# Rebalancing per-batch work between the Vector, Pool and Scalar engines: weight splitting, residual start, layernorm statistics and expert-routing steps move in the unit schedule

A Trainium2 kernel in raw Bass, reviewed for correctness before it was run.

## The reference

~~~python
import numpy as np
import jax
import jax.numpy as jnp
def _softmax(x, axis=-1):
    return jax.nn.softmax(x, axis=axis)
def _gelu(x):
    return jax.nn.gelu(x, approximate=True)
def _silu(x):
    return jax.nn.silu(x)
def _sigmoid(x):
    return jax.nn.sigmoid(x)
def _layernorm(x, axis=-1, eps=1e-05):
    m = jnp.mean(x, axis=axis, keepdims=True)
    v = jnp.var(x, axis=axis, keepdims=True)
    return (x - m) / jnp.sqrt(v + eps)
def _scatter_add(tgt, idx, src, axis=0):
    return tgt.at[idx].add(src)
def _segment_sum(src, seg, n):
    return jax.ops.segment_sum(src, seg, n)
kernel_name = 'mk_prb_d1_jaxref_r4_1e84d6'
def setup_inputs(seed: int=0):
    np.random.seed(seed)
    _w = jnp.asarray
    def _L0_attn_setup():
        import jax, jax.numpy as jnp
        import numpy as np
        N_HEADS = 16
        HEAD_DIM = 64
        ROPE_THETA = 10000.0
        EPS = 1e-06
        def _rmsnorm(x, w):
            rms = jnp.sqrt(jnp.mean(jnp.square(x), axis=-1, keepdims=True) + EPS)
            return x / rms * w
        def _rope(x, cos, sin):
            x1, x2 = jnp.split(x, 2, axis=-1)
            return jnp.concatenate([x1 * cos - x2 * sin, x1 * sin + x2 * cos], axis=-1)
        key = jax.random.key(seed)
        ks = jax.random.split(key, 3)
        B, T, C = (2, 512, 256)
        x = jax.random.normal(ks[0], (B, T, C), dtype=jnp.float32)
        wqkv = jax.random.normal(ks[1], (3 * N_HEADS * HEAD_DIM, C), dtype=jnp.float32) * C ** (-0.5)
        wo = jax.random.normal(ks[2], (C, N_HEADS * HEAD_DIM), dtype=jnp.float32) * (N_HEADS * HEAD_DIM) ** (-0.5)
        q_norm_w = jnp.ones((HEAD_DIM,), dtype=jnp.float32)
        k_norm_w = jnp.ones((HEAD_DIM,), dtype=jnp.float32)
        return {'x': x, 'wqkv': wqkv, 'wo': wo, 'q_norm_w': q_norm_w, 'k_norm_w': k_norm_w}
    _L0_attn_in = _L0_attn_setup()
    def _L0_ffn_setup():
        import jax, jax.numpy as jnp
        import numpy as np
        B, S, H, E = (2, 2048, 256, 8)
        SCALE = 0.5
        key = jax.random.key(seed)
        k1, k2 = jax.random.split(key)
        x = jax.random.normal(k1, (B, S, H), dtype=jnp.float32)
        gate_w = jax.random.normal(k2, (E, H), dtype=jnp.float32) * 0.02
        coeff = SCALE * (1.0 + 0.05 * jnp.arange(E, dtype=jnp.float32))
        expert_w = coeff[:, None, None] * jnp.eye(H, dtype=jnp.float32)
        return {'x': x, 'gate_w': gate_w, 'expert_w': expert_w}
    _L0_ffn_in = _L0_ffn_setup()
    _d = {'L0_attn_x': _L0_attn_in['x'], 'L0_attn_wqkv': _L0_attn_in['wqkv'], 'L0_attn_wo': _L0_attn_in['wo'], 'L0_attn_q_norm_w': _L0_attn_in['q_norm_w'], 'L0_attn_k_norm_w': _L0_attn_in['k_norm_w'], 'L0_ffn_gate_w': _L0_ffn_in['gate_w'], 'L0_ffn_expert_w': _L0_ffn_in['expert_w']}
    _x0 = _d['L0_attn_x']
    _d['L0_attn_x'] = jax.random.normal(jax.random.fold_in(jax.random.key(seed), 1), (16, 512, 256), dtype=_x0.dtype)
    del _x0
    return _d
def reference(L0_attn_x, L0_attn_wqkv, L0_attn_wo, L0_attn_q_norm_w, L0_attn_k_norm_w, L0_ffn_gate_w, L0_ffn_expert_w):
    def _L0_attn_ref(x, wqkv, wo, q_norm_w, k_norm_w):
        import jax, jax.numpy as jnp
        import numpy as np
        N_HEADS = 16
        HEAD_DIM = 64
        ROPE_THETA = 10000.0
        EPS = 1e-06
        def _rmsnorm(x, w):
            rms = jnp.sqrt(jnp.mean(jnp.square(x), axis=-1, keepdims=True) + EPS)
            return x / rms * w
        def _rope(x, cos, sin):
            x1, x2 = jnp.split(x, 2, axis=-1)
            return jnp.concatenate([x1 * cos - x2 * sin, x1 * sin + x2 * cos], axis=-1)
        B, T, C = x.shape
        H, D = (N_HEADS, HEAD_DIM)
        qkv = jnp.einsum('btc,oc->bto', x, wqkv)
        q, k, v = jnp.split(qkv, 3, axis=-1)
        def to_heads(t):
            return t.reshape(B, T, H, D).transpose(0, 2, 1, 3)
        q, k, v = (to_heads(q), to_heads(k), to_heads(v))
        q = _rmsnorm(q, q_norm_w)
        k = _rmsnorm(k, k_norm_w)
        inv_freq = 1.0 / ROPE_THETA ** (jnp.arange(0, D, 2, dtype=jnp.float32) / D)
        freqs = jnp.arange(T, dtype=jnp.float32)[:, None] * inv_freq
        cos, sin = (jnp.cos(freqs), jnp.sin(freqs))
        q = _rope(q, cos, sin)
        k = _rope(k, cos, sin)
        scale = D ** (-0.5)
        attn = jnp.einsum('bhtd,bhsd->bhts', q, k) * scale
        causal = jnp.tril(jnp.ones((T, T), dtype=bool))
        attn = jnp.where(causal, attn, -jnp.inf)
        attn = jax.nn.softmax(attn.astype(jnp.float32), axis=-1).astype(q.dtype)
        out = jnp.einsum('bhts,bhsd->bhtd', attn, v)
        out = out.transpose(0, 2, 1, 3).reshape(B, T, H * D)
        return jnp.einsum('bte,ce->btc', out, wo)
    def _L0_ffn_ref(x, gate_w, expert_w):
        import jax, jax.numpy as jnp
        import numpy as np
        B, S, H, E = (2, 2048, 256, 8)
        SCALE = 0.5
        scores = jnp.einsum('bsh,eh->bse', x, gate_w)
        chosen = jnp.argmax(scores, axis=-1)
        onehot = jax.nn.one_hot(chosen, gate_w.shape[0], dtype=x.dtype)
        expert_out = jnp.einsum('bsh,efh->bsef', x, expert_w)
        return x + jnp.einsum('bsef,bse->bsf', expert_out, onehot)
    x = L0_attn_x
    xn = _layernorm(x, axis=-1)
    x = x + _L0_attn_ref(xn, L0_attn_wqkv, L0_attn_wo, L0_attn_q_norm_w, L0_attn_k_norm_w) + _L0_ffn_ref(xn, L0_ffn_gate_w, L0_ffn_expert_w)
    return x
_drawn_inputs = setup_inputs
def setup_inputs(seed=0):
    import zlib
    import numpy as np
    out = dict(_drawn_inputs(seed))
    spreads = {'L0_attn_q_norm_w': (1.0, 0.6), 'L0_attn_k_norm_w': (1.0, 0.6)}
    factors = {}
    for name, (base, spread) in spreads.items():
        noise = np.random.default_rng([zlib.crc32(name.encode()), seed]).standard_normal(out[name].shape)
        drawn = base * np.exp(spread * noise) if base else spread * noise
        out[name] = jnp.asarray(drawn.astype(out[name].dtype))
    for name, factor in factors.items():
        out[name] = (out[name] * factor).astype(out[name].dtype)
    return out
~~~

## The kernel before

This version passed the check below.

Parts that the change does not touch are left out, as marked.

~~~python
from contextlib import ExitStack
from functools import lru_cache
import numpy as np
import concourse.bass as bass
from concourse import mybir
from concourse.alu_op_type import AluOpType as ALU
ACT = mybir.ActivationFunctionType
AX = mybir.AxisListType
F32 = mybir.dt.float32
F32R = mybir.dt.float32r
BF16 = mybir.dt.bfloat16
U32 = mybir.dt.uint32
I32 = mybir.dt.int32
P = 128
HEADS = 16
D = 64
HEADS_OF_PAIR = 2
PAIRS = HEADS // HEADS_OF_PAIR
SCALE = D ** -0.5
RMS_EPS = 1e-6
LN_EPS = 1e-5
MASKED = -1e30
TERMS = ((0, 0), (0, 1), (1, 0))
ITEMS = (1, 3, 2, 0)
BANKS = 4
GROUP = 2
DEPTH = 3
LAST = (1, 1, 1, 2, 2, 2, 3, 3, 3, 4, 4, 4, 5, 5, 5)
STATS_PAIR = 4
NORM_PAIR = 5
XT_PAIR = 6
START_PAIR = 1
CHOOSE_PAIR = 7
class Seen:
    def __init__(self, eng):
        self.eng, self.n = eng, {}
# ... lines 37 to 39 left out
def block_program(nc, x, wqkv_t, wo_t, norm_w, rope_cos, rope_sin, expert_t, out):
    B, T, C = x.shape
    NT = T // P
    NC = C // P
    E = expert_t.shape[2]
    PW = 2 * D
    U = B * PAIRS
    G = B // GROUP
    GT = GROUP * NT
    NS = GT + E - 1
    assert PW == P and E == PAIRS and C == 2 * P and T == 512 and B % GROUP == 0 and GROUP == 2
    x_rows = x.rearrange("b (t p) c -> b p t c", p=P)
    out_rows = out.rearrange("b (t p) c -> b p t c", p=P)
    with ExitStack() as ctx:
        def sb(name, shape, dt=F32):
            return ctx.enter_context(nc.sbuf_tensor(name, shape, dt))
        def sem(name):
            return ctx.enter_context(nc.semaphore(name))
# ... lines 58 to 120 left out
        w_dram = nc.dram_tensor("w_dram", [E, P, 2, NC, C], F32).ap()
        x_dram = [nc.dram_tensor(f"x_dram{n}", [NS * P, C], F32).ap() for n in range(2)]
        y_dram = [nc.dram_tensor(f"y_dram{n}", [NS * P, C], F32).ap() for n in range(2)]
        ps_s = [ctx.enter_context(nc.psum_tensor(f"ps_s{i}", [P, 2, 512], F32)) for i in range(2)]
        ps_g = [ctx.enter_context(nc.psum_tensor(f"ps_g{i}", [P, 512], F32)) for i in range(BANKS)]
# ... lines 126 to 165 left out
        s_rank = sem("s_rank")
        s_rank_taken = sem("s_rank_taken")
        s_slots = sem("s_slots")
        s_tiles = sem("s_tiles")
        s_x_zero = sem("s_x_zero")
        s_zeroed = sem("s_zeroed")
        s_scattered = sem("s_scattered")
        s_xs_loaded = [sem(f"s_xs_loaded{i}") for i in range(DEPTH)]
        s_w_tile = [sem(f"s_w_tile{i}") for i in range(DEPTH)]
        s_we_loaded = [sem(f"s_we_loaded{i}") for i in range(2)]
        s_we_split = sem("s_we_split")
        s_split_hi = sem("s_split_hi")
        s_we_stored = [sem(f"s_we_stored{i}") for i in range(2)]
        s_wo_loaded = sem("s_wo_loaded")
        s_wo_split = sem("s_wo_split")
        s_xs_t = sem("s_xs_t")
        s_xs_hi = sem("s_xs_hi")
# ... lines 183 to 186 left out
        s_y_back = [sem(f"s_y_back{i}") for i in range(2)]
        s_y_last = [sem(f"s_y_last{i}") for i in range(GROUP)]
        s_y_added = sem("s_y_added")
        s_proj = sem("s_proj")
        s_proj_added = sem("s_proj_added")
        s_out_stored = [sem(f"s_out_stored{i}") for i in range(2)]
        block = ctx.enter_context(nc.Block())
        units = range(-2, U + 3)
        def live(u):
            return 0 <= u < U
        def pair_of(u):
            return u % PAIRS
        def batch_of(u):
            return u // PAIRS
        def gate_cols(u):
            return E if pair_of(u) == 0 else 0
        def tile(t):
            return slice(t * P, (t + 1) * P)
        def width(k):
            return (ITEMS[k] + 1) * P
        def turns_x(u):
            return pair_of(u) == XT_PAIR and 0 <= batch_of(u) and batch_of(u) + 1 < B
        def ranks_in(u):
            return batch_of(u) // GROUP if live(u) and u % (GROUP * PAIRS) == PAIRS - 1 else None
        def slots_in(u):
            return ranks_in(u - 1)
        @lru_cache(None)
        def sorted_tiles(u):
            found = []
            for g in range(G):
                for s in range(NS):
                    if u == (U - 6 + LAST[s] if g == G - 1 else min(U - 6, g * GROUP * PAIRS + 13 + s)):
                        found.append(g * NS + s)
            return tuple(found)
        def tiles_now(u):
            return sorted_tiles(u) if u >= U - 6 else ()
        def tiles_before(u):
            return sorted_tiles(u - 1) if u - 1 < U - 6 else ()
        def back_in(u):
            for b in range(B):
                g, half = divmod(b, GROUP)
                if u == (U + half if g == G - 1 else g * GROUP * PAIRS + (29 if g < G - 2 else 28) + 3 * half):
                    return b
            return None
        def added_in(u):
            for b in range(B):
                g, half = divmod(b, GROUP)
                if u == (U + 1 + half if g == G - 1 else min(U, g * GROUP * PAIRS + (31 if g < G - 2 else 30) + 3 * half)):
                    return b
            return None
        def projection(u):
            if not 3 <= u < U + 3:
                return None
            return divmod(u - 3, 2)
# ... lines 241 to 322 left out
        def back_sem(b):
            return (s_y_last[b % GROUP], 16 * NT) if b >= B - GROUP else (s_y_back[b % 2], NT * loads(b))
        def loads(i, of=2):
            return 16 * (i // of + 1)
        staged = (prob_t[:, :, :, :].rearrange("p a t n -> p (a t n)"), prob[:, :, :].rearrange("p h n -> p (h n)"),
                  acc[:, 0:2, :, :].rearrange("p a t c -> p (a t c)"))
        def weight_chunks():
            stop = (0, E + 3 * PW, E + PAIRS * 3 * PW // 2, E + PAIRS * 3 * PW)
            places = ((0, 0), (0, stop[1]), (0, 2 * stop[1]), (0, stop[1] + stop[2]), (1, 0), (2, 0))
            for n, (to, at) in enumerate(places):
                c, first, last = n % NC, stop[n // NC], stop[n // NC + 1]
                yield w_qkv[:, :, c, first:last], wqkv_t[:, c, first:last], staged[to][:, at:at + last - first]
        wo_raw = acc[:, 2:4, :, :].rearrange("p a t (n c) -> p (a t n) c", c=C)
        we_raw = y_back[:, :, :].rearrange("p (n k) c -> p n k c", n=2)
        @block.sync
        def _(sp):
            sp.dma_start(xin[:, :, :], x_rows[0]).then_inc(s_x_first, 16)
            for n, (dst, src, raw) in enumerate(weight_chunks()):
                if n == 2:
                    for dst, table in ((nw[:, :, :], norm_w), (t_cos[:, :, 0, :], rope_cos), (t_sin[:, :, 0, :], rope_sin)):
                        sp.dma_start(dst, table).then_inc(s_consts_pool, 16)
                sp.dma_start(raw, src).then_inc(w_loaded[n], 16)
            sp.dma_start(wo_raw, wo_t).then_inc(s_wo_loaded, 16)
            sp.wait_ge(s_x_zero, 1)
            for n in range(2):
                sp.dma_start(x_dram[n].rearrange("(s p) c -> p s c", p=P),
                             xn[:, 1, 0:1, :].to_broadcast([P, NS, C])).then_inc(s_zeroed, 16)
            for e in range(2):
                sp.dma_start(we_raw[:, e, :, :], expert_t[:, :, e, :]).then_inc(s_we_loaded[e], 16)
            def fetch(i):
                g, s = divmod(i, NS)
                if i >= DEPTH:
                    sp.wait_ge(s_xs_t, i - DEPTH + 1)
                    sp.wait_ge(s_expert, i - DEPTH + 1)
                sp.wait_ge(s_scattered, 16 * GT * (g + 1))
                sp.dma_start(x_rows_s[:, i % DEPTH, :], x_dram[g % 2][s * P:(s + 1) * P, :])\
                    .then_inc(s_xs_loaded[i % DEPTH], 16)
                sp.wait_ge(s_tiles, g + 1)
                for n in range(2):
                    sp.wait_ge(s_we_stored[n], 16 * E // 2)
                e = sp.value_load(tile_expert_i[0:1, g % 2, s:s + 1], min_val=0, max_val=E - 1)
                sp.dma_start(w_tile[:, i % DEPTH, :, :, :].rearrange("p a c n -> p (a c n)").bitcast(F32),
                             w_dram[bass.ds(e, 1), :, :, :, :].rearrange("e p a c n -> p (e a c n)"))\
                    .then_inc(s_w_tile[i % DEPTH], 16)
            def store(i):
                g, s = divmod(i, NS)
                sp.wait_ge(s_ys, i + 1)
                sp.dma_start(y_dram[g % 2][s * P:(s + 1) * P, :], y_rows_s[:, i % 2, :]).then_inc(s_y_stored[i % 2], 16)
            def unit(u):
                if 0 <= u < E:
                    sp.wait_ge(s_we_split, u + 1)
                    sp.dma_start(w_dram[u], w_tile[:, u % 2, :, :, :].bitcast(F32)).then_inc(s_we_stored[u % 2], 16)
                    if u + 2 < E:
                        sp.dma_start(we_raw[:, u % 2, :, :], expert_t[:, :, u + 2, :]).then_inc(s_we_loaded[u % 2], 16)
                b = batch_of(u)
                if live(u) and pair_of(u) == START_PAIR and b + 1 < B:
                    sp.wait_ge(s_x_free, b + 1)
                    sp.dma_start(xin[:, :, :], x_rows[b + 1]).then_inc(s_x_loaded, 16)
                if u == E + 2:
                    for i in range(DEPTH):
                        fetch(i)
                for i in sorted_tiles(u):
                    store(i)
                    if i + DEPTH < G * NS:
                        fetch(i + DEPTH)
                b = added_in(u)
                if b is not None:
                    for n, rows in enumerate(row_parts(b)):
                        sp.wait_ge(s_y_added, b + 1 + n)
                        sp.dma_start(out_rows[b][:, rows, :], acc[:, b % 4, rows, :]).then_inc(s_out_stored[b % 2], 16)
            for u in units:
                unit(u)
            for n in range(2):
                sp.wait_ge(s_out_stored[n], 16 * (B // 2 + n))
        @block.gpsimd
        def _(pool):
# ... lines 399 to 407 left out
            pool.memset(onehot_b[:, GT * E:], 0.0)
            pool.memset(xn[:, 1, 0, :], 0.0).then_inc(s_x_zero, 1)
            pool.memset(neg_half[:, :, :], -0.5)
            pool.memset(qk_sq[:, :, :, D:D + 1], D * RMS_EPS)
# ... lines 412 to 434 left out
            def row_deviations(b):
                pool.wait_ge(s_var_pool, b + 1)
                pool.tensor_tensor(ln_rstd[:, :], ln_ve[:, :], neg_half[:, 0, :], ALU.pow).then_inc(s_rstd_dve, 1)
            def rotate(u, t):
                cos, sin, rot = [y.rearrange("p (h two d) -> p h two d", two=2, d=D // 2)
                                 for y in (qk_cos[:, t % 2, :], qk_sin[:, t % 2, :], qk_rot[:, t, :])]
                pool.wait_ge(s_products, NT * u + t + 1)
                for a in range(2):
                    r = pool.tensor_tensor(rot[:, :, a, :], cos[:, :, a, :], sin[:, :, 1 - a, :], ALU.add)
                r.then_inc(s_rot, 1)
            def scale(u, ts):
                pool.wait_ge(s_sums, NT * u + ts[-1] + 1)
                pool.tensor_tensor(rms_inv[:, ts[0]:ts[-1] + 1, :], ss[:, ts[0]:ts[-1] + 1, :], neg_half[:, :, :],
                                   ALU.pow).then_inc(s_pool_self, 1)
                pool.wait_ge(s_pool_self, seen(s_pool_self))
                for t in ts:
                    rot = qk_rot[:, t, :].rearrange("p (n d) -> p n d", d=D)
                    r = pool.tensor_tensor(rot, rot, rms_inv[:, t, :].unsqueeze(2).to_broadcast([P, 4, D]), ALU.mult)
                return r
            def scatter_rows(g, ts):
                pool.wait_ge(s_slots, g + 1)
                if g == 0 and ts.start == 0:
                    pool.wait_ge(s_zeroed, 32)
                for t in ts:
                    pool.indirect_dma_start(x_dram[g % 2], bass.IndirectOffsetOnAxis(ap=slot_i[:, g % 2, t:t + 1], axis=0),
                                            xn[:, t // NT, t % NT, :], None).then_inc(s_scattered, 16)
            def gather_rows(b, ts):
                g, half = divmod(b, GROUP)
                for n in range(2):
                    pool.wait_ge(s_y_stored[n], 16 * ((NS * (g + 1) + 1 - n) // 2))
                if 1 <= b < B - GROUP:
                    pool.wait_ge(s_y_added, b)
                for t in ts:
                    at = slot_i[:, g % 2, half * NT + t:half * NT + t + 1]
                    pool.indirect_dma_start(gathered(b)[:, t, :], None, y_dram[g % 2],
                                            bass.IndirectOffsetOnAxis(ap=at, axis=0)).then_inc(back_sem(b)[0], 16)
            def unit(u):
                if live(u + 1):
                    rotate(u + 1, 2)
                    rotate(u + 1, 3)
                    scale(u + 1, (2, 3)).then_inc(s_scaled, 1)
                if live(u) and pair_of(u) == STATS_PAIR and batch_of(u) + 1 < B:
                    row_deviations(batch_of(u) + 1)
                if scatters(u):
                    scatter_rows(*scatters(u))
                for b, ts in gathers(u):
                    gather_rows(b, ts)
                if live(u + 2):
                    if live(u + 1):
                        pool.wait_ge(s_qk_t, 2 * (u + 2))
# ... lines 485 to 488 left out
            pool.wait_ge(s_consts_pool, 48)
            pool.tensor_scalar(nw[:, 0, :], nw[:, 0, :], SCALE * D, None, ALU.mult)
            for table in (t_cos, t_sin):
                r = pool.tensor_copy(table[:, :, 1, :], table[:, :, 0, :])
# ... lines 493 to 501 left out
        def _(act):
# ... lines 503 to 522 left out
            def softmax(u, k):
# ... lines 524 to 529 left out
                if u == 0 and k == 0:
                    act.wait_ge(s_w_free, 6)
                for h in range(HEADS_OF_PAIR):
                    r = act.activation(prob[:, h, prob_at(k):prob_at(k) + w], score_ps(u, k)[:, h, :], ACT.Exp,
# ... lines 534 to 542 left out
            def scale_probs(u, k):
# ... lines 544 to 548 left out
                r.then_inc(s_scaled_prob[k], 1)
            def split_weights(n):
                act.wait_ge(s_wo_loaded, 16)
                act.activation(w_out[:, 0, n, :], wo_raw[:, n, :], ACT.Copy)
                act.wait_ge(s_we_loaded[n % 2], loads(n))
                if n >= 2:
                    act.wait_ge(s_we_stored[n % 2], loads(n - 2))
                act.activation(w_tile[:, n % 2, 0, :, :], we_raw[:, n % 2, :, :], ACT.Copy).then_inc(s_split_hi, 1)
            def take_o(u):
                act.wait_ge(s_o, u + 1)
# ... lines 559 to 563 left out
            def take_ys(u, i):
                act.wait_ge(s_expert, i + 1)
                if i >= 2:
                    act.wait_ge(s_y_stored[i % 2], loads(i - 2))
                act.activation(y_rows_s[:, i % 2, :], ps_g[g_bank(u, f"ex{i}")][:, 0:C], ACT.Copy).then_inc(s_ys, 1)
            def unit(u):
                now = tiles_now(u)
                if live(u - 1):
                    take_pt(u - 1, 2, 1)
                    scale_probs(u - 1, 3)
                if live(u):
                    softmax(u, 0)
                for i in tiles_before(u):
                    take_ys(u, i)
                if live(u - 1):
                    take_pt(u - 1, 3, 0)
                if turns_x(u):
                    for i in sorted_tiles(u):
                        take_xs(u, i)
                    take_xt(batch_of(u) + 1)
                if live(u):
                    softmax(u, 1)
                for i in sorted_tiles(u)[0:2] if not turns_x(u) else ():
                    take_xs(u, i)
                if live(u):
                    softmax(u, 3)
                if u == -1:
                    high_weights(2)
                    high_weights(3)
                if live(u + 2) and not turns_x(u):
                    take_qkv(u + 2, 0)
                if live(u - 1):
# ... lines 596 to 606 left out
                if live(u):
                    if u == 0:
                        act.wait_ge(s_w_free, 4)
                    take_pt(u, 1, 0)
                    softmax(u, 2)
# ... lines 612 to 621 left out
                if u == -1:
                    high_weights(4)
                    high_weights(5)
                if live(u + 2):
                    take_qkv(u + 2, 2)
                    take_qkv(u + 2, 3)
                if 0 <= u < E:
                    split_weights(u)
                if live(u):
                    take_pt(u, 2, 0)
            def high_weights(n):
                dst, src, raw = tuple(weight_chunks())[n]
                act.wait_ge(w_loaded[n], 16)
                act.activation(dst[:, 0, :], raw, ACT.Copy).then_inc(s_w_hi, 1)
# ... lines 636 to 641 left out
        def _(pe):
# ... lines 643 to 648 left out
            def product(ps, lhs, rhs, parts):
                for c in parts:
                    for a, b in TERMS:
                        r = pe.matmul(ps, lhs(a, c), rhs(b, c), start=(c == parts[0] and (a, b) == TERMS[0]),
                                      stop=(c == parts[-1] and (a, b) == TERMS[-1]))
                return r
            def transpose_xn(b):
                pe.wait_ge(s_xn_pe, b + 1)
                for c in range(NC):
                    ps = bank(xt_bank(b, c), (s_xt_lo, NC * b + c + 1))
# ... lines 659 to 661 left out
            def qkv(u, t):
# ... lines 663 to 666 left out
                if u in (1, PAIRS // 2) and t == 0:
                    pe.wait_ge(s_w_free, 4 if u == 1 else 6)
                n = NT * u + t
                product(bank(qkv_bank(u, t), (s_products, n + 1))[:, 0:gate + 3 * PW], lambda a, c: xn_t[:, a, c, tile(t)],
                        lambda w, c: w_qkv[:, w, c, at:at + gate + 3 * PW], range(NC)).then_inc(s_qkv, 1)
            def transpose_xs(u, i):
                pe.wait_ge(s_xs_loaded[i % DEPTH], loads(i, DEPTH))
                ps = bank(g_bank(u, f"xs{i}"), (s_xs_lo, i + 1))
                for c in range(NC):
                    r = pe.transpose(ps[:, tile(c)], x_rows_s[:, i % DEPTH, tile(c)], ident[:, :])
                r.then_inc(s_xs_t, 1)
            def expert(u, i):
                pe.wait_ge(s_xs_lo, i + 1)
                pe.wait_ge(s_w_tile[i % DEPTH], loads(i, DEPTH))
                product(bank(g_bank(u, f"ex{i}"), (s_ys, i + 1))[:, 0:C], lambda a, c: x_cols_s[:, i % DEPTH, a, c, :],
                        lambda w, c: w_tile[:, i % DEPTH, w, c, :], range(NC)).then_inc(s_expert, 1)
            def ranks(u):
                g, n = ranks_in(u), (GT + 1) * E
                pe.wait_ge(s_onehot, GROUP * (g + 1))
                ps = bank(g_bank(u, "rank"), (s_rank_taken, g + 1))
                pe.matmul(ps[:, 0:n], tri_b[:, :], onehot_b[:, :], start=True, stop=False, skip_group_check=True)
# ... lines 688 to 691 left out
            def project(u):
                group, half = projection(u)
                pe.wait_ge(s_o_lo, 2 * group + 2)
                pe.wait_ge(s_wo_split, pair_of(2 * group) + 2)
                ps = bank(g_bank(u, "proj"), (s_proj_added, u - 2))
                for t in (2 * half, 2 * half + 1):
# ... lines 698 to 707 left out
            def scores(u):
# ... lines 709 to 712 left out
                bank(g_bank(u, "s"), (s_prob[0], u + 1))
                def mask(h, k, half, first):
                    ident_h, mask_h = (ident_b, mask_b) if h == half else (ident_x, mask_x)
                    rows, at = slice(h * D, (h + 1) * D), ITEMS[k] * P
# ... lines 717 to 772 left out
            def unit(u):
# ... lines 774 to 798 left out
                if projection(u):
                    project(u)
                if ranks_in(u) is not None:
                    ranks(u)
                for i in now[1:3]:
# ... lines 804 to 816 left out
            transpose_xn(0)
            pe.wait_ge(s_w_free, 2)
            for u in units:
                unit(u)
        @block.vector
        def _(dve):
            seen = Seen(dve)
            def own(r):
                r.then_inc(s_dve_self, 1)
                dve.wait_ge(s_dve_self, seen(s_dve_self))
            def row_stats(b):
                if b >= 1:
                    dve.wait_ge(s_x_loaded, 16 * b)
                for t in range(NT):
                    r = dve.bn_stats(ln_stat[:, t, :], xin[:, t, :])
                own(r)
                for t in range(NT):
                    r = dve.bn_aggr(ln_mv[:, t, :], ln_stat[:, t, :])
                own(r)
                dve.tensor_scalar(ln_ve[:, :], ln_mv[:, :, 1], LN_EPS, None, ALU.add).then_inc(s_var_pool, 1)
            def normalise_x(b):
                dve.wait_ge(s_rstd_dve, b + 1)
                if b == 1:
                    dve.wait_ge(s_zeroed, 32)
                if b >= GROUP:
                    dve.wait_ge(s_scattered, 16 * GT * (b // GROUP))
                for t in range(NT):
                    r = dve.tensor_scalar(xn[:, b % GROUP, t, :], xin[:, t, :], ln_mv[:, t, 0:1], ln_rstd[:, t:t + 1],
                                          ALU.subtract, ALU.mult)
                r.then_inc(s_xn_pe, 1)
            def take_xt(b):
                for c in range(NC):
                    dve.wait_ge(s_xt_hi, NC * b + c + 1)
                    dve.tensor_tensor(xn_t[:, 1, c, :], ps_g[xt_bank(b, c)][:, :],
                                      xn_t[:, 0, c, :].bitcast(F32), ALU.subtract).then_inc(s_xt_lo, 1)
            def start_rows(b):
                if b >= 4:
                    dve.wait_ge(s_out_stored[b % 2], loads(b - 4))
                dve.tensor_tensor(acc[:, b % 4, :, :], xin[:, :, :], xn[:, b % GROUP, :, :], ALU.add).then_inc(s_x_free, 1)
            def choose(b):
                dve.wait_ge(s_gate, NT * (b + 1))
                for t in range(NT):
                    r = dve.max(top[:, t, :], scores_g[:, t, :])
                own(r)
                for t in range(NT):
                    r = dve.max_index(top_i[:, t, :], top[:, t, :], scores_g[:, t, :])
                own(r)
                own(dve.tensor_copy(chosen[:, :], top_i[:, :, 0]))
                at = b % GROUP * NT
                for t in range(NT):
                    r = dve.tensor_scalar(onehot[:, at + t, :], tile_no[:, 0:E], chosen[:, t:t + 1], None, ALU.is_equal)
                own(r)
                dve.tensor_copy(onehot_b[:, at * E:(at + NT) * E], onehot[:, at:at + NT, :].rearrange("p t e -> p (t e)"))\
                    .then_inc(s_onehot, 1)
            def take_rank(u):
                g = ranks_in(u)
                dve.wait_ge(s_rank, g + 1)
                dve.tensor_copy(rank[:, :, :].rearrange("p t e -> p (t e)"), ps_g[g_bank(u, "rank")][:, 0:(GT + 1) * E])\
                    .then_inc(s_rank_taken, 1)
            def find_slots(g):
                dve.wait_ge(s_rank_taken, g + 1)
                own(dve.tensor_tensor(filled[:, :, :], rank[:, GT, :].unsqueeze(2).to_broadcast([P, E, GT]),
                                      thresholds[:, :].unsqueeze(1).to_broadcast([P, E, GT]), ALU.is_gt))
                own(dve.tensor_reduce(tiles_of_e[:, :], filled[:, :, :], AX.X, ALU.add))
                own(dve.tensor_tensor(earlier[:, :, :], before[:, :, :], tiles_of_e[:, :].unsqueeze(1).to_broadcast([P, E, E]),
                                      ALU.mult))
                own(dve.tensor_reduce(first_tile[:, :], earlier[:, :, :], AX.X, ALU.add))
                own(dve.scalar_tensor_tensor(slot_of_e[:, :, :], first_tile[:, :].unsqueeze(1).to_broadcast([P, GT, E]),
                                             float(P), rank[:, 0:GT, :], ALU.mult, ALU.add))
                own(dve.tensor_tensor(slot_of_e[:, :, :], slot_of_e[:, :, :], onehot[:, :, :], ALU.mult))
                own(dve.tensor_reduce(slot[:, :], slot_of_e[:, :, :], AX.X, ALU.add))
                dve.tensor_copy(slot_i[:, g % 2, :], slot[:, :]).then_inc(s_slots, 1)
            def find_tiles(g):
                own(dve.tensor_tensor(end_tile[:, :], first_tile[:, :], tiles_of_e[:, :], ALU.add))
                own(dve.tensor_tensor(passed[:, :, :], tile_no[:, :].unsqueeze(2).to_broadcast([P, NS, E]),
                                      end_tile[:, :].unsqueeze(1).to_broadcast([P, NS, E]), ALU.is_ge))
                own(dve.tensor_reduce(tile_expert[:, :], passed[:, :, :], AX.X, ALU.add))
                own(dve.tensor_scalar(tile_expert[:, :], tile_expert[:, :], float(E - 1), None, ALU.min))
                dve.tensor_copy(tile_expert_i[:, g % 2, :], tile_expert[:, :]).then_inc(s_tiles, 1)
            def take_xs(u, i):
                dve.wait_ge(s_xs_hi, i + 1)
                dve.tensor_tensor(x_cols_s[:, i % DEPTH, 1, :, :].rearrange("p c t -> p (c t)"),
                                  ps_g[g_bank(u, f"xs{i}")][:, 0:C],
                                  x_cols_s[:, i % DEPTH, 0, :, :].rearrange("p c t -> p (c t)").bitcast(F32), ALU.subtract)\
                    .then_inc(s_xs_lo, 1)
            def add_experts(b, rows):
                dve.wait_ge(*back_sem(b))
                dve.wait_ge(s_proj_added, PAIRS * b + (PAIRS if rows.stop == NT else PAIRS - 1))
                dve.tensor_tensor(acc[:, b % 4, rows, :], acc[:, b % 4, rows, :], gathered(b)[:, rows, :], ALU.add)\
                    .then_inc(s_y_added, 1)
            def split_weights(n):
                dve.wait_ge(s_split_hi, n + 1)
                dve.tensor_tensor(w_out[:, 1, n, :], wo_raw[:, n, :], w_out[:, 0, n, :].bitcast(F32), ALU.subtract)\
                    .then_inc(s_wo_split, 1)
                dve.tensor_tensor(w_tile[:, n % 2, 1, :, :], we_raw[:, n % 2, :, :], w_tile[:, n % 2, 0, :, :].bitcast(F32),
                                  ALU.subtract).then_inc(s_we_split, 1)
            def rope_products(u, t):
                n, gate = NT * u + t, gate_cols(u)
                dve.wait_ge(s_v, n + 1)
                if n >= 2:
                    dve.wait_ge(s_rot, n - 1)
                src = ps_g[qkv_bank(u, t)][:, gate:gate + 2 * PW].rearrange("p (n h d) -> p n h d", n=2, h=2)
# ... lines 919 to 921 left out
                r.then_inc(s_products, 1)
                dve.tensor_reduce(ss[:, t, :], qk_sq[:, t % 2, :, :], AX.X, ALU.add).then_inc(s_sums, 1)
            def take_qk(u):
                for n, dst in enumerate((k_t, q_t)):
                    dve.wait_ge(s_qk_hi, 2 * u + n + 1)
                    dve.tensor_tensor(dst[:, 1, :], ps_g[qk_bank(u, n)][:, :], dst[:, 0, :].bitcast(F32), ALU.subtract)\
                        .then_inc(s_qk_lo, 1)
            def row_max(u, k):
# ... lines 930 to 933 left out
            def scale_probs(u, n):
# ... lines 935 to 938 left out
                for k in (2 * n, 2 * n + 1):
                    if not narrow(k):
                        w = width(k)
                        for h in range(HEADS_OF_PAIR):
                            r = dve.tensor_scalar(prob[:, h, prob_at(k):prob_at(k) + w], prob[:, h, prob_at(k):prob_at(k) + w],
                                                  sum_inv[:, k, h:h + 1], None, ALU.mult)
                        r.then_inc(s_scaled_prob[k], 1)
            def take_o(u):
                dve.wait_ge(s_o_hi, u + 1)
                dve.tensor_tensor(o_t[:, 1, u % 4, :], ps_g[g_bank(u + 1, "o")][:, :], o_t[:, 0, u % 4, :].bitcast(F32), ALU.subtract)\
                    .then_inc(s_o_lo, 1)
            def take_projection(u):
                group, half = projection(u)
                b, i = batch_of(2 * group), g_bank(u, "proj")
                rows = slice(2 * half, 2 * half + 2)
                dve.wait_ge(s_proj, u - 2)
                if u >= 5:
                    dve.wait_ge(s_proj_added, u - 4)
                dve.tensor_tensor(acc[:, b % 4, rows, :], ps_g[i][:, :].rearrange("p (t c) -> p t c", c=C),
                                  acc[:, b % 4, rows, :], ALU.add).then_inc(s_proj_added, 1)
            def unit(u):
                now = tiles_now(u)
                if live(u + 1):
# ... lines 962 to 967 left out
                if turns_x(u):
                    for i in sorted_tiles(u):
                        take_xs(u, i)
                    take_xt(batch_of(u) + 1)
                if u == -1:
                    low_weights(2)
                    low_weights(3)
                if live(u) and batch_of(u) + 1 < B and pair_of(u) == NORM_PAIR:
                    normalise_x(batch_of(u) + 1)
                if live(u) and batch_of(u) + 1 < B and pair_of(u) == STATS_PAIR:
                    row_stats(batch_of(u) + 1)
                if slots_in(u) == G - 1:
                    find_slots(slots_in(u))
                    find_tiles(slots_in(u))
                if u == 0:
                    choose(0)
                if live(u) and pair_of(u) == START_PAIR:
                    start_rows(batch_of(u))
                if live(u + 1) and pair_of(u) == CHOOSE_PAIR and u > 0:
                    choose(batch_of(u) + 1)
                if slots_in(u) is not None and slots_in(u) < G - 1:
                    find_slots(slots_in(u))
                if slots_in(u - 1) is not None and slots_in(u - 1) < G - 1:
                    find_tiles(slots_in(u - 1))
                if live(u):
                    scale_probs(u, 0)
                for i in sorted_tiles(u)[0:2] if not turns_x(u) else ():
                    take_xs(u, i)
                if live(u + 2) and not turns_x(u):
                    rope_products(u + 2, 0)
                if live(u - 1):
# ... lines 999 to 1003 left out
                if live(u + 2):
                    rope_products(u + 2, 1)
                if projection(u):
                    take_projection(u)
                if ranks_in(u) is not None:
                    take_rank(u)
                b = added_in(u)
                if b is not None:
                    for rows in row_parts(b):
                        add_experts(b, rows)
                if live(u):
                    scale_probs(u, 1)
                if live(u + 1):
                    take_qk(u + 1)
                if u == -1:
                    low_weights(4)
                    low_weights(5)
                if live(u + 2):
                    rope_products(u + 2, 2)
                if 0 <= u < E:
                    split_weights(u)
            def low_weights(n):
                dst, src, raw = tuple(weight_chunks())[n]
                dve.wait_ge(s_w_hi, n + 1)
                dve.tensor_tensor(dst[:, 1, :], raw, dst[:, 0, :].bitcast(F32), ALU.subtract)\
                    .then_inc(s_w_free, 1)
            dve.wait_ge(s_x_first, 16)
            row_stats(0)
            normalise_x(0)
            low_weights(0)
            low_weights(1)
            take_xt(0)
            dve.wait_ge(s_iota_dve, 1)
            own(dve.tensor_scalar(thresholds[:, :], tile_no[:, 0:GT], float(P), None, ALU.mult))
            dve.wait_ge(s_tables, 1)
            for u in units:
                unit(u)
def rope_tables(T, half):
    f = np.float32
    expo = (np.arange(0, 2 * half, 2, dtype=f) / f(2 * half)).astype(np.float64)
    inv = (1.0 / (10000.0 ** expo).astype(f).astype(np.float64)).astype(f)
    ang = (np.arange(T, dtype=f)[:, None] * inv).astype(np.float64)
    return np.cos(ang).astype(f), np.sin(ang).astype(f)
def kernel(**inputs):
# ... lines 1048 to 1050 left out
    B, T, C = x.shape
    nt, ncp = T // P, C // P
    wqkv = np.asarray(inputs["L0_attn_wqkv"])
    wqkv_t = wqkv.reshape(3, PAIRS, 2 * D, ncp, P).transpose(4, 3, 1, 0, 2).reshape(P, ncp, PAIRS * 6 * D)
    wo_t = np.asarray(inputs["L0_attn_wo"]).reshape(C, PAIRS, 2 * D).transpose(2, 1, 0)
    gate_w = np.asarray(inputs["L0_ffn_gate_w"])
    gate_t = gate_w.reshape(-1, ncp, P).transpose(2, 1, 0)
# ... lines 1058 to 1070 left out
    args = [nc.dram_tensor(k, a.shape, mybir.dt.from_np(a.dtype), kind="ExternalInput").ap() for k, a in arrays.items()]
    args.append(nc.dram_tensor("out", x.shape, F32, kind="ExternalOutput").ap())
# ... lines 1073 to 1076 left out
~~~

## The change

The change takes load off the Vector engine and spreads what remains over more units. The low parts of the output and expert weights and the residual start `x + xn` move to Pool, the latter in two halves. Layernorm statistics, normalisation and the expert choice are cut into pieces that run in neighbouring units. For every group but the last, ranking and slot finding move one unit later. The scatter semaphore is split by batch half, so a normalisation waits only for the half of `xn` it overwrites.

~~~diff
--- before.py
+++ after.py
@@ -25,10 +25,10 @@
 BANKS = 4
 GROUP = 2
 DEPTH = 3
 LAST = (1, 1, 1, 2, 2, 2, 3, 3, 3, 4, 4, 4, 5, 5, 5)
-STATS_PAIR = 4
-NORM_PAIR = 5
+STATS_PAIR = 3
+NORM_PAIR = 4
 XT_PAIR = 6
 START_PAIR = 1
 CHOOSE_PAIR = 7
 class Seen:
@@ -168,9 +168,9 @@
         s_slots = sem("s_slots")
         s_tiles = sem("s_tiles")
         s_x_zero = sem("s_x_zero")
         s_zeroed = sem("s_zeroed")
-        s_scattered = sem("s_scattered")
+        s_scattered = [sem(f"s_scattered{n}") for n in range(GROUP)]
         s_xs_loaded = [sem(f"s_xs_loaded{i}") for i in range(DEPTH)]
         s_w_tile = [sem(f"s_w_tile{i}") for i in range(DEPTH)]
         s_we_loaded = [sem(f"s_we_loaded{i}") for i in range(2)]
         s_we_split = sem("s_we_split")
@@ -206,11 +206,13 @@
             return (ITEMS[k] + 1) * P
         def turns_x(u):
             return pair_of(u) == XT_PAIR and 0 <= batch_of(u) and batch_of(u) + 1 < B
         def ranks_in(u):
-            return batch_of(u) // GROUP if live(u) and u % (GROUP * PAIRS) == PAIRS - 1 else None
+            if u == U - PAIRS - 1:
+                return G - 1
+            return batch_of(u) // GROUP if live(u) and u % (GROUP * PAIRS) == PAIRS and u < U - PAIRS else None
         def slots_in(u):
-            return ranks_in(u - 1)
+            return G - 1 if u == U - PAIRS else ranks_in(u - 1) if u < U - PAIRS else None
         @lru_cache(None)
         def sorted_tiles(u):
             found = []
             for g in range(G):
@@ -353,9 +355,10 @@
                 g, s = divmod(i, NS)
                 if i >= DEPTH:
                     sp.wait_ge(s_xs_t, i - DEPTH + 1)
                     sp.wait_ge(s_expert, i - DEPTH + 1)
-                sp.wait_ge(s_scattered, 16 * GT * (g + 1))
+                for n in range(GROUP):
+                    sp.wait_ge(s_scattered[n], 16 * NT * (g + 1))
                 sp.dma_start(x_rows_s[:, i % DEPTH, :], x_dram[g % 2][s * P:(s + 1) * P, :])\
                     .then_inc(s_xs_loaded[i % DEPTH], 16)
                 sp.wait_ge(s_tiles, g + 1)
                 for n in range(2):
@@ -375,9 +378,9 @@
                     if u + 2 < E:
                         sp.dma_start(we_raw[:, u % 2, :, :], expert_t[:, :, u + 2, :]).then_inc(s_we_loaded[u % 2], 16)
                 b = batch_of(u)
                 if live(u) and pair_of(u) == START_PAIR and b + 1 < B:
-                    sp.wait_ge(s_x_free, b + 1)
+                    sp.wait_ge(s_x_free, 2 * (b + 1))
                     sp.dma_start(xin[:, :, :], x_rows[b + 1]).then_inc(s_x_loaded, 16)
                 if u == E + 2:
                     for i in range(DEPTH):
                         fetch(i)
@@ -456,9 +459,9 @@
                 if g == 0 and ts.start == 0:
                     pool.wait_ge(s_zeroed, 32)
                 for t in ts:
                     pool.indirect_dma_start(x_dram[g % 2], bass.IndirectOffsetOnAxis(ap=slot_i[:, g % 2, t:t + 1], axis=0),
-                                            xn[:, t // NT, t % NT, :], None).then_inc(s_scattered, 16)
+                                            xn[:, t // NT, t % NT, :], None).then_inc(s_scattered[t // NT], 16)
             def gather_rows(b, ts):
                 g, half = divmod(b, GROUP)
                 for n in range(2):
                     pool.wait_ge(s_y_stored[n], 16 * ((NS * (g + 1) + 1 - n) // 2))
@@ -467,15 +470,35 @@
                 for t in ts:
                     at = slot_i[:, g % 2, half * NT + t:half * NT + t + 1]
                     pool.indirect_dma_start(gathered(b)[:, t, :], None, y_dram[g % 2],
                                             bass.IndirectOffsetOnAxis(ap=at, axis=0)).then_inc(back_sem(b)[0], 16)
+            def split_weights(n):
+                pool.wait_ge(s_split_hi, n + 1)
+                pool.tensor_tensor(w_out[:, 1, n, :], wo_raw[:, n, :], w_out[:, 0, n, :].bitcast(F32), ALU.subtract)\
+                    .then_inc(s_wo_split, 1)
+                pool.tensor_tensor(w_tile[:, n % 2, 1, :, :], we_raw[:, n % 2, :, :], w_tile[:, n % 2, 0, :, :].bitcast(F32),
+                                   ALU.subtract).then_inc(s_we_split, 1)
+            def start_rows(b, half):
+                rows = slice(half * NT // 2, (half + 1) * NT // 2)
+                if b >= 4 and half == 0:
+                    pool.wait_ge(s_out_stored[b % 2], loads(b - 4))
+                if half == 0:
+                    pool.wait_ge(s_xn_pe, b + 1)
+                if b < 4 and half == 0:
+                    pool.wait_ge(s_w_free, 6)
+                pool.tensor_tensor(acc[:, b % 4, rows, :], xin[:, rows, :], xn[:, b % GROUP, rows, :], ALU.add)\
+                    .then_inc(s_x_free, 1)
             def unit(u):
                 if live(u + 1):
                     rotate(u + 1, 2)
                     rotate(u + 1, 3)
                     scale(u + 1, (2, 3)).then_inc(s_scaled, 1)
                 if live(u) and pair_of(u) == STATS_PAIR and batch_of(u) + 1 < B:
                     row_deviations(batch_of(u) + 1)
+                if 0 <= u < E:
+                    split_weights(u)
+                if live(u) and pair_of(u) in (0, START_PAIR):
+                    start_rows(batch_of(u), pair_of(u))
                 if scatters(u):
                     scatter_rows(*scatters(u))
                 for b, ts in gathers(u):
                     gather_rows(b, ts)
@@ -570,8 +593,10 @@
                 now = tiles_now(u)
                 if live(u - 1):
                     take_pt(u - 1, 2, 1)
                     scale_probs(u - 1, 3)
+                if 0 <= u < E:
+                    split_weights(u)
                 if live(u):
                     softmax(u, 0)
                 for i in tiles_before(u):
                     take_ys(u, i)
@@ -624,10 +649,8 @@
                     high_weights(5)
                 if live(u + 2):
                     take_qkv(u + 2, 2)
                     take_qkv(u + 2, 3)
-                if 0 <= u < E:
-                    split_weights(u)
                 if live(u):
                     take_pt(u, 2, 0)
             def high_weights(n):
                 dst, src, raw = tuple(weight_chunks())[n]
@@ -823,45 +846,45 @@
             seen = Seen(dve)
             def own(r):
                 r.then_inc(s_dve_self, 1)
                 dve.wait_ge(s_dve_self, seen(s_dve_self))
-            def row_stats(b):
-                if b >= 1:
+            def row_stats(b, ts):
+                if b >= 1 and ts.start == 0:
                     dve.wait_ge(s_x_loaded, 16 * b)
-                for t in range(NT):
+                for t in ts:
                     r = dve.bn_stats(ln_stat[:, t, :], xin[:, t, :])
                 own(r)
+            def row_means(b):
                 for t in range(NT):
                     r = dve.bn_aggr(ln_mv[:, t, :], ln_stat[:, t, :])
                 own(r)
                 dve.tensor_scalar(ln_ve[:, :], ln_mv[:, :, 1], LN_EPS, None, ALU.add).then_inc(s_var_pool, 1)
-            def normalise_x(b):
-                dve.wait_ge(s_rstd_dve, b + 1)
-                if b == 1:
-                    dve.wait_ge(s_zeroed, 32)
-                if b >= GROUP:
-                    dve.wait_ge(s_scattered, 16 * GT * (b // GROUP))
-                for t in range(NT):
+            def normalise_x(b, ts):
+                if ts.start == 0:
+                    dve.wait_ge(s_rstd_dve, b + 1)
+                    if b == 1:
+                        dve.wait_ge(s_zeroed, 32)
+                    if b >= GROUP:
+                        dve.wait_ge(s_scattered[b % GROUP], 16 * NT * (b // GROUP))
+                for t in ts:
                     r = dve.tensor_scalar(xn[:, b % GROUP, t, :], xin[:, t, :], ln_mv[:, t, 0:1], ln_rstd[:, t:t + 1],
                                           ALU.subtract, ALU.mult)
-                r.then_inc(s_xn_pe, 1)
+                if ts.stop == NT:
+                    r.then_inc(s_xn_pe, 1)
             def take_xt(b):
                 for c in range(NC):
                     dve.wait_ge(s_xt_hi, NC * b + c + 1)
                     dve.tensor_tensor(xn_t[:, 1, c, :], ps_g[xt_bank(b, c)][:, :],
                                       xn_t[:, 0, c, :].bitcast(F32), ALU.subtract).then_inc(s_xt_lo, 1)
-            def start_rows(b):
-                if b >= 4:
-                    dve.wait_ge(s_out_stored[b % 2], loads(b - 4))
-                dve.tensor_tensor(acc[:, b % 4, :, :], xin[:, :, :], xn[:, b % GROUP, :, :], ALU.add).then_inc(s_x_free, 1)
-            def choose(b):
+            def find_top(b):
                 dve.wait_ge(s_gate, NT * (b + 1))
                 for t in range(NT):
                     r = dve.max(top[:, t, :], scores_g[:, t, :])
                 own(r)
                 for t in range(NT):
                     r = dve.max_index(top_i[:, t, :], top[:, t, :], scores_g[:, t, :])
                 own(r)
+            def mark_chosen(b):
                 own(dve.tensor_copy(chosen[:, :], top_i[:, :, 0]))
                 at = b % GROUP * NT
                 for t in range(NT):
                     r = dve.tensor_scalar(onehot[:, at + t, :], tile_no[:, 0:E], chosen[:, t:t + 1], None, ALU.is_equal)
@@ -872,16 +895,17 @@
                 g = ranks_in(u)
                 dve.wait_ge(s_rank, g + 1)
                 dve.tensor_copy(rank[:, :, :].rearrange("p t e -> p (t e)"), ps_g[g_bank(u, "rank")][:, 0:(GT + 1) * E])\
                     .then_inc(s_rank_taken, 1)
-            def find_slots(g):
+            def find_first(g):
                 dve.wait_ge(s_rank_taken, g + 1)
                 own(dve.tensor_tensor(filled[:, :, :], rank[:, GT, :].unsqueeze(2).to_broadcast([P, E, GT]),
                                       thresholds[:, :].unsqueeze(1).to_broadcast([P, E, GT]), ALU.is_gt))
                 own(dve.tensor_reduce(tiles_of_e[:, :], filled[:, :, :], AX.X, ALU.add))
                 own(dve.tensor_tensor(earlier[:, :, :], before[:, :, :], tiles_of_e[:, :].unsqueeze(1).to_broadcast([P, E, E]),
                                       ALU.mult))
                 own(dve.tensor_reduce(first_tile[:, :], earlier[:, :, :], AX.X, ALU.add))
+            def find_slots(g):
                 own(dve.scalar_tensor_tensor(slot_of_e[:, :, :], first_tile[:, :].unsqueeze(1).to_broadcast([P, GT, E]),
                                              float(P), rank[:, 0:GT, :], ALU.mult, ALU.add))
                 own(dve.tensor_tensor(slot_of_e[:, :, :], slot_of_e[:, :, :], onehot[:, :, :], ALU.mult))
                 own(dve.tensor_reduce(slot[:, :], slot_of_e[:, :, :], AX.X, ALU.add))
@@ -903,14 +927,8 @@
                 dve.wait_ge(*back_sem(b))
                 dve.wait_ge(s_proj_added, PAIRS * b + (PAIRS if rows.stop == NT else PAIRS - 1))
                 dve.tensor_tensor(acc[:, b % 4, rows, :], acc[:, b % 4, rows, :], gathered(b)[:, rows, :], ALU.add)\
                     .then_inc(s_y_added, 1)
-            def split_weights(n):
-                dve.wait_ge(s_split_hi, n + 1)
-                dve.tensor_tensor(w_out[:, 1, n, :], wo_raw[:, n, :], w_out[:, 0, n, :].bitcast(F32), ALU.subtract)\
-                    .then_inc(s_wo_split, 1)
-                dve.tensor_tensor(w_tile[:, n % 2, 1, :, :], we_raw[:, n % 2, :, :], w_tile[:, n % 2, 0, :, :].bitcast(F32),
-                                  ALU.subtract).then_inc(s_we_split, 1)
             def rope_products(u, t):
                 n, gate = NT * u + t, gate_cols(u)
                 dve.wait_ge(s_v, n + 1)
                 if n >= 2:
@@ -951,8 +969,10 @@
                 group, half = projection(u)
                 b, i = batch_of(2 * group), g_bank(u, "proj")
                 rows = slice(2 * half, 2 * half + 2)
                 dve.wait_ge(s_proj, u - 2)
+                if pair_of(2 * group) == 0:
+                    dve.wait_ge(s_x_free, 2 * b + half + 1)
                 if u >= 5:
                     dve.wait_ge(s_proj_added, u - 4)
                 dve.tensor_tensor(acc[:, b % 4, rows, :], ps_g[i][:, :].rearrange("p (t c) -> p t c", c=C),
                                   acc[:, b % 4, rows, :], ALU.add).then_inc(s_proj_added, 1)
@@ -971,25 +991,33 @@
                     take_xt(batch_of(u) + 1)
                 if u == -1:
                     low_weights(2)
                     low_weights(3)
-                if live(u) and batch_of(u) + 1 < B and pair_of(u) == NORM_PAIR:
-                    normalise_x(batch_of(u) + 1)
-                if live(u) and batch_of(u) + 1 < B and pair_of(u) == STATS_PAIR:
-                    row_stats(batch_of(u) + 1)
+                if live(u) and batch_of(u) + 1 < B:
+                    b = batch_of(u) + 1
+                    if pair_of(u) == STATS_PAIR - 1:
+                        row_stats(b, range(0, 2))
+                    if pair_of(u) == STATS_PAIR:
+                        row_stats(b, range(2, NT))
+                        row_means(b)
+                    if pair_of(u) == NORM_PAIR:
+                        normalise_x(b, range(0, 2))
+                    if pair_of(u) == NORM_PAIR + 1:
+                        normalise_x(b, range(2, NT))
+                    if pair_of(u) == CHOOSE_PAIR:
+                        find_top(b)
+                        if b == B - 1:
+                            mark_chosen(b)
+                if u == 0:
+                    find_top(0)
+                if live(u) and pair_of(u) == 0 and (u == 0 or batch_of(u) < B - 1):
+                    mark_chosen(batch_of(u))
                 if slots_in(u) == G - 1:
+                    find_first(G - 1)
+                    find_slots(G - 1)
+                    find_tiles(G - 1)
+                elif slots_in(u) is not None:
                     find_slots(slots_in(u))
-                    find_tiles(slots_in(u))
-                if u == 0:
-                    choose(0)
-                if live(u) and pair_of(u) == START_PAIR:
-                    start_rows(batch_of(u))
-                if live(u + 1) and pair_of(u) == CHOOSE_PAIR and u > 0:
-                    choose(batch_of(u) + 1)
-                if slots_in(u) is not None and slots_in(u) < G - 1:
-                    find_slots(slots_in(u))
-                if slots_in(u - 1) is not None and slots_in(u - 1) < G - 1:
-                    find_tiles(slots_in(u - 1))
                 if live(u):
                     scale_probs(u, 0)
                 for i in sorted_tiles(u)[0:2] if not turns_x(u) else ():
                     take_xs(u, i)
@@ -1006,8 +1034,12 @@
                 if projection(u):
                     take_projection(u)
                 if ranks_in(u) is not None:
                     take_rank(u)
+                    if ranks_in(u) < G - 1:
+                        find_first(ranks_in(u))
+                if slots_in(u) is not None and slots_in(u) < G - 1:
+                    find_tiles(slots_in(u))
                 b = added_in(u)
                 if b is not None:
                     for rows in row_parts(b):
                         add_experts(b, rows)
@@ -1019,18 +1051,17 @@
                     low_weights(4)
                     low_weights(5)
                 if live(u + 2):
                     rope_products(u + 2, 2)
-                if 0 <= u < E:
-                    split_weights(u)
             def low_weights(n):
                 dst, src, raw = tuple(weight_chunks())[n]
                 dve.wait_ge(s_w_hi, n + 1)
                 dve.tensor_tensor(dst[:, 1, :], raw, dst[:, 0, :].bitcast(F32), ALU.subtract)\
                     .then_inc(s_w_free, 1)
             dve.wait_ge(s_x_first, 16)
-            row_stats(0)
-            normalise_x(0)
+            row_stats(0, range(NT))
+            row_means(0)
+            normalise_x(0, range(NT))
             low_weights(0)
             low_weights(1)
             take_xt(0)
             dve.wait_ge(s_iota_dve, 1)
~~~

## The check

The check is the build for the chip, then a run in the instruction-level simulator with its race detector on. The run must end, and the outputs must be finite and agree with the reference within bounds. The ways it can end:

A. it passes
B. a data race: two accesses to the same memory (SBUF, PSUM or DRAM) that nothing orders, a PSUM bank conflict among them
C. a semaphore race: a wait that different increments can meet, or an increment or clear that is not ordered with a wait and can change what the wait sees
D. deadlock or hang: instructions wait on each other for ever, whether the build finds the cycle, the simulator stops, or the run times out
E. NaN or inf turns up in an output or on the way
F. wrong values: finite, but they differ from the reference by more than the check allows
G. a read of memory that was never written or still holds another tile's data, or an access out of bounds
H. the build refuses the kernel: no space, an operand or instruction that the hardware rules do not allow, or a check of the builder such as low-precision accumulation
I. the chip stops the program with an error

## The review, before the run

With B=16: U=128 units, G=8 groups, NT=4, GT=8, NS=15.

**Schedule.** `ranks_in` now gives u=16g+8 for g=0..6 (u=120 is excluded) and u=119 for g=7. `slots_in` gives 16g+9, and 120 for the last group. `mark_chosen(b)` runs at u=8b, except b=15, which runs at 119. So `s_onehot` reaches 2(g+1) early in Vector unit 16g+8, or 119, before PE's `ranks`. `find_first` follows `take_rank`. `find_slots` and `find_tiles` follow one unit later, and `onehot` is next overwritten at 16g+16. Safe.

**`xn` reuse.** There are four scatters per half, 64 counts per group. `normalise_x(b)` waits `s_scattered[b % GROUP]` for `16 * NT * (b // GROUP)`: b=2 needs 64 on half 0, b=3 needs 64 on half 1. SP's `fetch` waits for both halves. No later group can feed these waits early, because its slots come after the normalisations that waited.

Pool's `start_rows(b)` also reads `xn`. It increments `s_x_free`, SP waits 2(b+1) before loading `xin`, and `row_stats(b+1)` waits for that load. So `normalise_x(b+2)` comes after the read.

**`xin`.** Both Vector's and Pool's reads finish before the reload: normalisation signals `s_xn_pe`, Pool waits on it, then signals `s_x_free`. Statistics at pair 2 wait on `s_x_loaded`, and the load is issued in SP's unit at pair 1. SP's preceding store needs only the Scalar engine's early `take_ys` of pair 1. No cycle.

**`acc`.** Slots 0 and 1 hold staged weights, and `pool.wait_ge(s_w_free, 6)` covers the Vector and Scalar reads. Slots 2 and 3 hold `wo_raw`. Pool reads it in units 0..7, after the Scalar engine's `s_split_hi`, and overwrites it from unit 16.

For b>=4, Pool waits for the store of b-4. With even b, that store sits in SP unit 8b-1, while Pool waits in unit 8b. SP must first complete a `y` store, which needs `take_ys` early in Scalar unit 8b. That needs q and k scaled in Pool unit 8b-1, and at most `scale(u + 1, (2, 3))` ahead of `start_rows`. Of the rope products of that Vector unit, only the last needs a rotation placed later in Pool unit 8b. A stall, not a cycle.

`take_projection` at u=8b+3 and 8b+4 waits `s_x_free` for 2b+1 and 2b+2, and the row halves match (0:2, 2:4).

**Weight split.** `s_wo_split` and `s_we_split` now have Pool as sole producer, eight each. Scalar split n needs SP unit n-2, which needs Pool split n-2. `w_tile` reuse is ordered through `s_we_stored`, then `s_split_hi`. SP unit 1 takes its split before its `xin` load, and Pool unit 1 performs them in that order. The operands are SBUF only, so Pool may touch them. The subtraction is unchanged. The float32r output on Pool is the only dtype novelty.

**Layernorm.** `row_means` at pair 3 precedes Pool's `row_deviations` at pair 3, which precedes normalisation at pairs 4 and 5. `s_xn_pe` rises only when `ts.stop == NT`, before the transpose at pair 6. The prologue passes `range(NT)`, so it also signals.

**PSUM.** The rank bank keeps its place after `project` on PE and after `take_projection` on Vector. Its next user waits on `s_rank_taken` through `bank`.

**Least trust.** `scatters(u)` is not shown. `find_slots` has moved from 16g+8 to 16g+9. A scatter fixed in Pool unit 16g+8 would wait for Vector unit 16g+9. Vector would be held at the end of 16g+8 for `rotate(u + 2, 0)`, which follows the scatter: a deadlock. A schedule built on `slots_in`, or beginning at 16g+9, is fine. The old full-scatter wait at unit 16g+13 bounded the last scatter by about that unit. A one-unit shift still fits unless the last scatter was already at that bound or, since `normalise_x` now waits for half 0 at unit 16g+12, a half-0 scatter was already at 16g+12.

A 81%, B 4%, C 2%, D 8%, E 0.5%, F 1.5%, G 1%, H 2%, I 0%.

Forecast: A.

## The result

The version passed the check. It also gave the right result on a Trainium2 chip.

## Why

The check passed and the chip result was right. What follows is a reading of the code. No earlier try and no run with a part left out is shown, so every slip named below is not run.

**Residual start on Pool.** `acc` used to be started and accumulated on one engine; now Pool starts it and Vector accumulates. Two added waits order the two engines on `acc`, beside the `s_out_stored` wait that moved with `start_rows`; a third added one, `pool.wait_ge(s_xn_pe, b + 1)`, puts Pool's read of `xn` after Vector's normalisation.

- `take_projection` at u = 8b+3 and 8b+4 has `dve.wait_ge(s_x_free, 2 * b + half + 1)`. Pool gives one increment per half, rows 0:2 and then 2:4, and the projection halves are the same rows. For every batch but the last, an indirect order exists as well: `row_stats` at pair 2 waits for an `xin` load that SP issues after both halves. The new wait states the order directly, the last batch included.
- `acc[:, 0:2]` serves as staging for the sixth weight chunk. `pool.wait_ge(s_w_free, 6)` keeps Pool off it until all six chunks are split. Vector met this by its own order before; Pool needs an order across engines. In Pool unit 0 the rotations ahead of `start_rows` also wait for a rope product that Vector issues after `low_weights(5)`, so the new wait states directly what that chain implies.

SP's wait became `2 * (b + 1)`. Left at `b + 1`, it would be met for b = 0 after the first half only, and `xin` could be reloaded while Pool still had rows 2:4 to read.

**`xn` reuse.** Group g, for g from 0 to 6, finds its slots in Vector unit 16g+9, and half 0 is overwritten by `normalise_x(2g+2)` at 16g+12. The wait `s_scattered[b % GROUP]` for `16 * NT * (b // GROUP)` asks for 64 counts per group and half, which is four DMAs of 16. Half 1 is overwritten only from 16g+20. `fetch` in SP waits for both halves, so no tile is loaded before all eight scatters have landed. A later group cannot raise the count early, because its rows are normalised only after the same wait.

**Routing in pieces.** For groups 0 to 6 the order on Vector is:

- unit 16g: `mark_chosen(2g)`;
- unit 16g+8: `mark_chosen(2g+1)`, later `take_rank` and `find_first`;
- unit 16g+9: `find_slots`, later `find_tiles`;
- unit 16g+16: the first rewrite of `onehot`.

The last group keeps 119 and 120: `ranks_in` returns `G - 1` at `U - PAIRS - 1`, and `u < U - PAIRS` stops a second answer at 120. For that group `mark_chosen(15)` must run at 119, which `if b == B - 1` provides. At 120 it would follow the unit whose `take_rank` needs it, and Vector would wait on a rank that PE could not start.

**Weight split.** Pool is now the only producer of `s_wo_split` and `s_we_split`, eight increments each. Scalar's split n sits in unit n and, for n of 2 or more, needs the load that SP issues in unit n-2, after Pool's split n-2. In unit 1, SP waits for the split before the `xin` load, and Pool performs `split_weights` before `start_rows`, so the two sequences agree.

**Earlier statistics.** The first half of `row_stats` now sits at pair 2, one unit after the load at pair 1. That load needs Pool's second `start_rows`, whose predecessors in Pool, as far as the printed lines show, need Vector up to earlier units or the start of that one. In those lines the chain points backwards.

Not settled: the body of `scatters` and several Vector and Pool lines are left out above. The pass shows that their schedule is compatible with slots at 16g+9, but not by how many units.

## On a chip

The Trainium skill's GPSIMD Engine Reference says consecutive Pool instructions are no barrier between cores. By the code, the moved Pool operations read and write the same partitions, so they do not lean on such a barrier. The chip result was right; whether the rebalancing made the kernel faster is not shown.

## The review in hindsight

The forecast was right. In the printed code the lost same-engine orders have named waits, among them `s_x_free` before the first projections, `s_xn_pe` before Pool reads `xn`, and `s_w_free` of 6 before the staged `acc`. The scatter wait was already there across engines; split by half, it asks for 64 counts per group before `xn` is overwritten. The unit numbers for ranks and slots, 16g+8 and 16g+9 with 119 and 120 for the last group, also hold.

One step was thinner than it read: "SP's preceding store needs only the Scalar engine's early `take_ys` of pair 1." Between that store and the `xin` load, SP also runs `fetch(i + DEPTH)`, which can wait on scatters and tiles. The code closes it. The pair-0 units that handle tiles are 16g+16 and 16g+24, with s = 3 and s = 11, so they fetch s = 6 and s = 14 of the same group, whose scatters and tiles are already complete. The first fetch of the next group comes at 16g+25, after the `xin` load of that unit.

The place of least trust, `scatters(u)`, was a fair choice, since it is left out above and the slots moved by a unit. The pass settles that it does not block.

## What to carry to other kernels

When work moves from one engine to another, list every buffer whose accesses were ordered within the old engine, and find the wait that now orders them across the two engines. When one instruction is split in two, recount every wait on its semaphore, since a threshold left unscaled can be met before the second half is done. When a step slides by a unit, write down the unit numbers of producer and consumer for the first, a middle and the last group, and check that no chain of waits closes into a cycle.
